# A change to a kernel

A Trainium2 kernel in raw Bass. Each change is traced through the code before it is run; then its result is given, and at the end why.

## The inputs

From the reference program:

~~~python
kernel_name = 'mk_macaron_d1_jaxref_r4_f59096'
_drawn_inputs = setup_inputs
def setup_inputs(seed: int=0):
    np.random.seed(seed)
    _w = jnp.asarray
    def _L0_attn_setup():
        import jax, jax.numpy as jnp
        import numpy as np
        B, S, D = (2, 512, 512)
        HQ = 16
        DH = D // HQ
        key = jax.random.key(seed)
        ks = jax.random.split(key, 9)
        sd = 1.0 / np.sqrt(D)
        return {'x': jax.random.normal(ks[0], (B, S, D), jnp.float32), 'Wq': jax.random.normal(ks[1], (D, D), jnp.float32) * sd, 'bq': jnp.zeros((D,), jnp.float32), 'Wk': jax.random.normal(ks[2], (D, DH), jnp.float32) * sd, 'bk': jnp.zeros((DH,), jnp.float32), 'Wv': jax.random.normal(ks[3], (D, DH), jnp.float32) * sd, 'bv': jnp.zeros((DH,), jnp.float32), 'Wo': jax.random.normal(ks[4], (D, D), jnp.float32) * sd, 'bo': jnp.zeros((D,), jnp.float32)}
    _L0_attn_in = _L0_attn_setup()
    def _L0_ffn_setup():
        import jax, jax.numpy as jnp
        import numpy as np
        TOPK = 6
        CAP = 256
        ROUTE_SCALE = 1.0
        key = jax.random.key(seed)
        k = jax.random.split(key, 6)
        B, T, C = (2, 512, 512)
        E, H, HS = (64, 64, 128)
        std = 0.01
        return {'x': jax.random.normal(k[0], (B, T, C), jnp.float32), 'w_gate': jax.random.normal(k[1], (C, E), jnp.float32) * std, 'w_shared_up': jax.random.normal(k[2], (C, 2 * HS), jnp.float32) * std, 'w_shared_down': jax.random.normal(k[3], (HS, C), jnp.float32) * std, 'w_up': jax.random.normal(k[4], (E, C, 2 * H), jnp.float32) * std, 'w_down': jax.random.normal(k[5], (E, H, C), jnp.float32) * std}
    _L0_ffn_in = _L0_ffn_setup()
    _d = {'L0_attn_x': _L0_attn_in['x'], 'L0_attn_Wq': _L0_attn_in['Wq'], 'L0_attn_bq': _L0_attn_in['bq'], 'L0_attn_Wk': _L0_attn_in['Wk'], 'L0_attn_bk': _L0_attn_in['bk'], 'L0_attn_Wv': _L0_attn_in['Wv'], 'L0_attn_bv': _L0_attn_in['bv'], 'L0_attn_Wo': _L0_attn_in['Wo'], 'L0_attn_bo': _L0_attn_in['bo'], 'L0_ffn_w_gate': _L0_ffn_in['w_gate'], 'L0_ffn_w_shared_up': _L0_ffn_in['w_shared_up'], 'L0_ffn_w_shared_down': _L0_ffn_in['w_shared_down'], 'L0_ffn_w_up': _L0_ffn_in['w_up'], 'L0_ffn_w_down': _L0_ffn_in['w_down']}
    _x0 = _d['L0_attn_x']
    _d['L0_attn_x'] = jax.random.normal(jax.random.fold_in(jax.random.key(seed), 1), (2, 2048, 512), dtype=_x0.dtype)
    del _x0
    return _d
def setup_inputs(seed=0):
    import zlib
    import numpy as np
    out = dict(_drawn_inputs(seed))
    spreads = {'L0_attn_bq': (0.0, 0.8),
     'L0_attn_bk': (0.0, 0.8),
     'L0_attn_bv': (0.0, 0.1),
     'L0_attn_bo': (0.0, 0.1)}
    factors = {'L0_ffn_w_gate': 8.0,
     'L0_ffn_w_shared_up': 8.0,
     'L0_ffn_w_shared_down': 8.0,
     'L0_ffn_w_up': 8.0,
     'L0_ffn_w_down': 8.0}
    for name, (base, spread) in spreads.items():
        noise = np.random.default_rng([zlib.crc32(name.encode()), seed]).standard_normal(out[name].shape)
        drawn = base * np.exp(spread * noise) if base else spread * noise
        out[name] = jnp.asarray(drawn.astype(out[name].dtype))
    for name, factor in factors.items():
        out[name] = (out[name] * factor).astype(out[name].dtype)
    return out
~~~

## The kernel

This version passes the check below. Parts that the changes do not touch are left out, as marked.

~~~python
from contextlib import ExitStack
import concourse.bass as bass
from concourse import mybir
F32 = mybir.dt.float32
F32R = mybir.dt.float32r
BF16 = mybir.dt.bfloat16
U32 = mybir.dt.uint32
ALU = mybir.AluOpType
ACT = mybir.ActivationFunctionType
X = mybir.AxisListType.X
P = 128
B, S, C = 2, 2048, 512
N = B * S
NT = N // P
CK = C // P
E, H, HS = 64, 64, 128
TOPK, CAP = 6, 256
# ... lines 18 to 20 left out
TURN = 4
NTURN = NT // TURN
DH, HQ = 32, 16
HG = 4
QT = 512
STEPS = S // P
CHUNKS = N // QT
GPC = HQ // HG
GROUPS = CHUNKS * GPC
A = 32
def begin(eng, *sems):
    for s in sems:
        eng.sem_inc(s, A)
class Memory:
    def __init__(self, nc, ctx, tag):
        self.nc, self.ctx, self.tag, self.made = nc, ctx, tag, []
    def sb(self, name, shape, dt=F32):
        return self.ctx.enter_context(self.nc.sbuf_tensor(f"{self.tag}_{name}", shape, dt))
    def ps(self, name, shape, dt=F32):
        return self.ctx.enter_context(self.nc.psum_tensor(f"{self.tag}_{name}", shape, dt))
    def sem(self, name):
        self.made.append(self.nc.alloc_semaphore(f"{self.tag}_{name}"))
        return self.made[-1]
# ... lines 44 to 51 left out
        "ident": m.sb("ident", [P, P]),
# ... lines 53 to 61 left out
        "pool_on": m.sem("pool_on"),
# ... lines 63 to 83 left out
            pool.sem_inc(k["pool_on"], 1)
# ... lines 85 to 89 left out
            pool.sem_inc(k["pool_on"], 1)
    return k
def route(nc, tag, k, wts, x_d, xn_d, sums, copy_x):
    w_gate, w_su, w_sd = wts
    RING = 4 * TURN
    x_view = x_d.rearrange("(i t p) c -> i p t c", t=TURN, p=P)
    row_view = xn_d[0:N, :].rearrange("(i t p) c -> i p t c", t=TURN, p=P)
    with ExitStack() as ctx:
# ... lines 98 to 108 left out
        xT = m.sb("xT", [P, 4, CK, P])
# ... lines 110 to 122 left out
        own = m.sb("own", [P, TURN, E])
# ... lines 124 to 127 left out
        slots_f = m.sb("slots", [P, CAP])
        free = m.sb("free", [P, E, HALVES])
        pT = m.ps("pT", [P, 2, CK, P])
# ... lines 131 to 134 left out
        s_w = m.sem("w")
# ... lines 136 to 138 left out
        s_ve = m.sem("ve")
        s_rs = m.sem("rs")
        s_xn = m.sem("xn")
        s_tr = m.sem("tr")
        s_xT = m.sem("xT")
# ... lines 144 to 161 left out
        with nc.Block() as block:
# ... lines 163 to 197 left out
            def _(pool):
# ... lines 199 to 202 left out
                    pool.sem_inc(k["pool_on"], 1)
                    pool.wait_ge(s_xn, A + t - 1)
                    pool.sem_inc(k["pool_on"], 1)
                    pool.tensor_tensor(rstd[:, t % 2:t % 2 + 1], ve[:, t % 2:t % 2 + 1], k["half"][:, :], ALU.pow
                                       ).then_inc(s_rs, 1)
                def one_hots(t):
                    i, j = t // TURN, t % TURN
                    pool.wait_ge(s_pd, A + i + 1)
                    pool.sem_inc(k["pool_on"], 1)
                    pool.wait_ge(s_oh, A + t - 1)
                    pool.sem_inc(k["pool_on"], 1)
                    for q in range(TOPK):
                        ins = pool.tensor_scalar(hot[:, t % 2, q, :], k["place"][:, :], pos[i % 2][:, j, q:q + 1],
# ... lines 216 to 223 left out
            def _(pe):
                begin(pe, s_tr, s_up, s_dn, s_pos, s_oh)
                def transposes(t):
                    pe.wait_ge(s_xn, A + t + 1)
                    pe.wait_ge(s_xT, A + t - 1)
                    for c in range(CK):
                        ins = pe.transpose(pT[:, t % 2, c, :], xn[:, t % RING, c * P:(c + 1) * P], k["ident"][:, :])
                    ins.then_inc(s_tr, 1)
                def products(t):
                    pe.wait_ge(s_xT, A + t + 1)
                    pe.wait_ge(s_hs, A + t - 1)
                    h = t % 2
                    for c in range(CK):
                        pe.matmul(pU[:, h, 2 * HS:2 * HS + E], xT[:, t % 4, c, :], wg[:, c, :], start=c == 0,
                                  stop=c == CK - 1)
                    for o in (0, HS):
                        for c in range(CK):
                            ins = pe.matmul(pU[:, h, o:o + P], wsu[:, c, o:o + HS], xT[:, t % 4, c, :],
                                            start=c == 0, stop=c == CK - 1)
                    ins.then_inc(s_up, 1)
# ... lines 244 to 247 left out
                def positions(i):
                    pe.wait_ge(s_mask, A + i + 1)
                    pe.wait_ge(s_pd, A + i)
                    for j in range(TURN):
# ... lines 252 to 255 left out
                        ins = pe.matmul(o, k["ones"][:, :], cum[:, :], start=False, stop=True)
                    ins.then_inc(s_pos, 1)
                def enter(t):
                    i, j = t // TURN, t % TURN
                    pe.wait_ge(s_hot, A + t + 1)
                    for q in range(TOPK):
                        o = q % 2 * E
                        ins = pe.matmul(pTab[o:o + E, 0:CAP], eq[i % 2][:, j, q, :], hot[:, t % 2, q, :],
# ... lines 264 to 279 left out
                for h in range(HALVES):
                    for e in range(2):
                        ins = pe.matmul(pP[:, h * E:(h + 1) * E], slots_f[:, h * P:(h + 1) * P],
# ... lines 283 to 311 left out
            def _(dve):
# ... lines 313 to 343 left out
                def select(i):
# ... lines 345 to 351 left out
                    dve.tensor_reduce(wsum[:, :], v8[:, :, 0:TOPK], X, ALU.add).then_inc(s_sel, 1)
# ... lines 353 to 361 left out
                def picks(i):
# ... lines 363 to 369 left out
                    dve.tensor_tensor(own[:, :, :], sc[i % 3][:, :, :], mask[:, :, :], ALU.mult).then_inc(s_sel, 1)
                    with nc.allow_low_precision(reason="counts up to 32 are exact in bfloat16"):
                        dve.tensor_reduce(msum[:, :], mask[:, :, :].rearrange("p j e -> p e j"), X,
                                          ALU.add).then_inc(s_sel, 1)
# ... lines 374 to 377 left out
                def place(i):
                    base = A + 1 + i * 16
                    dve.wait_ge(s_pos, A + i + 1)
                    dve.tensor_tensor(
                        eqp[:, :, :, :], eq[i % 2][:, :, :, :],
                        pP[:, 0:TURN * E].rearrange("p (j e) -> p j e", e=E).unsqueeze(2)
                        .to_broadcast([P, TURN, TOPK, E]), ALU.mult).then_inc(s_sel, 1)
                    dve.wait_ge(s_sel, base + 14)
                    dve.tensor_tensor(cum[:, :], cum[:, :], msum[:, :], ALU.add).then_inc(s_sel, 1)
                    dve.wait_ge(s_sel, base + 15)
                    dve.wait_ge(s_hot, A + (i - 1) * TURN)
                    dve.tensor_reduce(pos[i % 2][:, :, :], eqp[:, :, :, :], X, ALU.add).then_inc(s_pd, 1)
# ... lines 390 to 412 left out
                dve.wait_ge(s_oh, A + NT)
# ... lines 414 to 422 left out
def experts(nc, tag, k, w_up, w_down, xn_d, sums):
    PAIRS = E // 2
    Q = 2 * HALVES
    RING = 4
    up_view = w_up.rearrange("(g a) (p c) h -> g p a c h", a=2, p=P)
    down_view = w_down.rearrange("(g a) h c -> g (a h) c", a=2)
    with ExitStack() as ctx:
# ... lines 430 to 433 left out
        xT = [m.sb(f"xT{b}", [P, CK, 2, CAP]) for b in range(2)]
# ... lines 435 to 438 left out
        pT = m.ps("pT", [P, 2, 512])
# ... lines 440 to 442 left out
        s_w = m.sems("w", 2)
        s_wd = m.sems("wd", 2)
        s_add = m.sems("add", 2)
# ... lines 446 to 457 left out
        with nc.Block() as block:
            @block.sync
            def _(sp):
                begin(sp, *s_w, *s_wd)
                for e in range(PAIRS):
                    sp.wait_ge(s_up, A + e - 1)
                    for a in range(2):
                        sp.dma_start(wup[e % 2][:, a, :, :], up_view[e, :, a, :, :]).then_inc(s_w[e % 2], 16)
                    sp.wait_ge(s_dn[1], A + (e - 1) * HALVES)
                    sp.dma_start(wdn[e % 2][:, :], down_view[e, :, :]).then_inc(s_wd[e % 2], 16)
                for b in range(2):
                    sp.wait_ge(s_w[b], A + 32 * PAIRS // 2)
                    sp.wait_ge(s_wd[b], A + 16 * PAIRS // 2)
            @block.gpsimd
            def _(pool):
                def gather(e):
                    if e >= RING:
                        pool.wait_ge(s_ea, A + (e - RING + 1) * HALVES)
                        pool.sem_inc(k["pool_on"], 1)
                        pool.wait_ge(s_ed, A + (e - RING + 1) * HALVES)
                        pool.sem_inc(k["pool_on"], 1)
# ... lines 479 to 484 left out
                def add_rows(e):
                    for a in range(2):
# ... lines 487 to 490 left out
                        pool.sem_inc(k["pool_on"], 1)
                        if e > 0:
                            pool.wait_ge(s_add[a], e * (16 * HALVES))
                            pool.sem_inc(k["pool_on"], 1)
                        for h in range(HALVES):
                            pool.indirect_dma_start(
                                sums[a], bass.IndirectOffsetOnAxis(ap=k["table"][:, 2 * e + a, h:h + 1], axis=0),
                                res[e % 2][:, a, h, :], None, compute_op=ALU.add, bounds_check=N + P - 1,
                                oob_is_err=True).then_inc(s_add[a], 16)
# ... lines 500 to 504 left out
                for a in range(2):
                    pool.wait_ge(s_add[a], PAIRS * (16 * HALVES))
                    pool.sem_inc(k["pool_on"], 1)
            @block.tensor
            def _(pe):
                begin(pe, s_tr, s_up, *s_dn)
                def gathered(e):
                    pe.wait_ge(s_g[e % RING], (e // RING + 1) * (16 * Q))
                    for a in range(2):
                        for half in range(2):
# ... lines 515 to 518 left out
                            for c in (2 * half, 2 * half + 1):
                                for h in range(HALVES):
                                    o = (c % 2) * CAP + h * P
                                    t = pe.transpose(pT[:, half, o:o + P],
                                                     rows[e % RING][:, a * HALVES + h, c:C:CK],
                                                     k["ident"][:, :])
                            t.then_inc(s_tr, 1)
                def up(e):
                    b = e % 2
                    pe.wait_ge(s_w[b], A + (e // 2 + 1) * 32)
# ... lines 529 to 531 left out
                    for v in range(2):
                        for c in range(CK):
                            for a in range(2):
                                t = pe.matmul(pU[b][a * H:(a + 1) * H, v, :], wup[b][:, a, c, v * H:(v + 1) * H],
                                              xT[b][:, c, a, :], start=c == 0, stop=c == CK - 1)
                    t.then_inc(s_up, 1)
                def down(e):
# ... lines 539 to 541 left out
                    for h in range(HALVES):
                        pe.wait_ge(s_ea, A + (e - 1) * HALVES + (h + 1))
                        pe.wait_ge(s_ed, A + (e - 1) * HALVES + (h + 1))
                        for a in range(2):
                            own = slice(a * H, (a + 1) * H)
                            pe.matmul(pD[:, h, a, :], hid[b][own, h * P:(h + 1) * P], wdn[b][own, :],
# ... lines 548 to 556 left out
            def _(act):
                begin(act, s_ca, s_sg, s_ea)
                def gathered(e, a):
                    act.wait_ge(s_tr, A + e * 4 + (2 * a + 1))
                    act.wait_ge(s_up, A + e - 1)
                    act.activation(xT[e % 2][:, 0:2, a, :], pT[:, 0, :].rearrange("p (c n) -> p c n", c=2),
                                   ACT.Copy).then_inc(s_ca, 1)
# ... lines 564 to 567 left out
                def weighted(e):
                    if e > 1:
                        act.wait_ge(s_add[0], (e - 1) * (16 * HALVES))
                    act.wait_ge(s_g[e % RING], (e // RING + 1) * (16 * Q))
                    for h in range(HALVES):
                        act.wait_ge(s_dn[0], A + e * HALVES + (h + 1))
                        act.activation(res[e % 2][:, 0, h, :], pD[:, h, 0, :], ACT.Copy,
                                       scale=rows[e % RING][:, h, C + 2 * e:C + 2 * e + 1]).then_inc(s_ea, 1)
# ... lines 576 to 584 left out
            def _(dve):
                begin(dve, s_cd, s_gs, s_hid, s_ed)
                def gathered(e, a):
                    dve.wait_ge(s_tr, A + e * 4 + (2 * a + 2))
                    dve.wait_ge(s_up, A + e - 1)
                    dve.tensor_copy(xT[e % 2][:, 2:4, a, :], pT[:, 1, :].rearrange("p (c n) -> p c n", c=2)
# ... lines 591 to 597 left out
                def weighted(e):
                    if e > 1:
                        dve.wait_ge(s_add[1], (e - 1) * (16 * HALVES))
                    dve.wait_ge(s_g[e % RING], (e // RING + 1) * (16 * Q))
                    for h in range(HALVES):
                        dve.wait_ge(s_dn[1], A + e * HALVES + (h + 1))
                        dve.tensor_scalar(res[e % 2][:, 1, h, :], pD[:, h, 1, :],
                                          rows[e % RING][:, HALVES + h, C + 2 * e + 1:C + 2 * e + 2], None, ALU.mult
# ... lines 606 to 616 left out
def combine(nc, tag, sums, out):
    with ExitStack() as ctx:
        m = Memory(nc, ctx, tag)
        RING = 3
        got = [[m.sb(f"got{b}{a}", [P, TURN, C]) for a in range(2)] for b in range(RING)]
        s_g = m.sems("g", RING)
        s_add = m.sem("add")
        s_out = m.sems("out", RING)
        out_view = out.rearrange("b (i p) c -> p (b i) c", p=P)
        with nc.Block() as block:
            @block.vector
            def _(dve):
                begin(dve, s_add)
                for i in range(NTURN):
                    b = i % RING
                    dve.wait_ge(s_g[b], A + (i // RING + 1) * 32)
                    dve.tensor_tensor(got[b][0][:, :, :], got[b][0][:, :, :], got[b][1][:, :, :], ALU.add
                                      ).then_inc(s_add, 1)
            @block.sync
            def _(sp):
                begin(sp, *s_out, *s_g)
                def load(i):
                    b = i % RING
                    sp.wait_ge(s_out[b], A + i // RING * 16)
                    for a in range(2):
                        src = sums[a][i * (TURN * P):(i + 1) * (TURN * P), :].rearrange("(t p) c -> p t c", p=P)
                        sp.dma_start(got[b][a][:, :, :], src).then_inc(s_g[b], 16)
                def store(i):
                    sp.wait_ge(s_add, A + i + 1)
                    sp.dma_start(out_view[:, i * TURN:(i + 1) * TURN, :], got[i % RING][0][:, :, :]
                                 ).then_inc(s_out[i % RING], 16)
                for i in range(RING):
                    load(i)
                for i in range(NTURN):
                    store(i)
                    if i + RING < NTURN:
                        load(i + RING)
                for b in range(RING):
                    sp.wait_ge(s_out[b], A + 16 * len(range(b, NTURN, RING)))
def project(nc, tag, k, w, q_d, kT, v_sb, sums, xb_d):
    wq, bq, wk, bk, wv, bv, wo, bo = w
    NORM = 3
    RING = 4
    scale = float(DH) ** -0.5
# ... lines 661 to 680 stand in the diff
        k32 = m.sb("k32", [P, QT])
# ... lines 682 to 688 stand in the diff
        s_g = m.sems("g", RING)
        s_xo = m.sems("xo", RING)
        s_add = m.sem("add")
        s_st = m.sem("st")
        s_ve = m.sem("ve")
        s_rs = m.sem("rs")
# ... lines 695 to 704 stand in the diff
        s_vb = m.sem("vb")
        s_kh = m.sem("kh")
        s_kl = m.sem("kl")
        s_q = m.sems("q", 2)
        q_view = q_d.rearrange("(c g l p) n -> c g l p n", c=CHUNKS, g=GPC, l=2)
        def slots(slot, extra=1):
            for t in range(NT + extra * TURN):
                slot(t, t // TURN, t % TURN, t // TURN % 2)
        def comes(t):
            return 0 <= t < NT
        with nc.Block() as block:
            @block.sync
            def _(sp):
# ... lines 718 to 730 stand in the diff
                        src = sums[a][i * (TURN * P):(i + 1) * (TURN * P), :].rearrange("(t p) c -> p t c", p=P)
                        sp.dma_start(got[i % RING][a][:, :, :], src).then_inc(s_g[i % RING], 16)
                def store_x(i):
                    sp.wait_ge(s_xb, A + (i + 1) * TURN)
                    dst = xb_d[i * (TURN * P):(i + 1) * (TURN * P), :].rearrange("(t p) c -> p t c", p=P)
                    sp.dma_start(dst, got[i % RING][0][:, :, :]).then_inc(s_xo[i % RING], 16)
                def store_q(c):
                    for g in range(GPC):
                        sp.wait_ge(s_hi, A + c * GPC + (g + 1))
                        sp.dma_start(q_view[c, g, 0, :, :], qhi[g % 2][:, :].bitcast(F32)).then_inc(s_q[g % 2], 16)
                        sp.wait_ge(s_lo, A + c * GPC + (g + 1))
                        sp.dma_start(q_view[c, g, 1, :, :], qlo[g % 2][:, :].bitcast(F32)).then_inc(s_q[g % 2], 16)
                for i in range(3):
                    load(i)
                for i in range(NTURN):
                    if i + 3 < NTURN:
                        load(i + 3)
                    if i > 0:
                        store_q(i - 1)
                    store_x(i)
                store_q(NTURN - 1)
                for b in range(RING):
                    sp.wait_ge(s_xo[b], A + 16 * NTURN // RING)
                for b in range(2):
# ... lines 755 to 761 stand in the diff
                    pool.tensor_tensor(rstd[:, n:n + 1], ve[:, n:n + 1], k["half"][:, 0:1], ALU.pow
                                       ).then_inc(s_rs, 1)
# ... lines 764 to 812 stand in the diff
                    act.activation(q32[g % 2][:, :], pQ[:, g % 2, :], ACT.Identity, scale=scale,
                                   bias=bqs[:, g:g + 1]).then_inc(s_q32, 1)
                    act.wait_ge(s_q32, A + i * GPC + (g + 1))
                    act.wait_ge(s_q[g % 2], A + (i * 2 + g // 2) * 32)
                    act.activation(qhi[g % 2][:, :], q32[g % 2][:, :], ACT.Copy).then_inc(s_hi, 1)
                def keys(i):
                    act.wait_ge(s_pk, A + i + 1)
                    act.activation(kT[0:3 * DH, bass.ds(i * QT, QT)], pK[0:3 * DH, :], ACT.Identity,
                                   bias=bk_sb[0:3 * DH, :]).then_inc(s_kh, 1)
# ... lines 822 to 845 stand in the diff
                    dve.wait_ge(s_g[i % RING], A + (i // RING + 1) * 32)
                    dve.tensor_tensor(x_tile(t), x_tile(t), got[i % RING][1][:, j, :], ALU.add).then_inc(s_add, 1)
                def moments(t, j):
                    dve.wait_ge(s_add, A + t + 1)
                    dve.sem_inc(k["dve_on"], 1)
                    dve.bn_stats(stats[:, j, :], x_tile(t)).then_inc(s_st, 1)
                def aggregate(t, j):
                    dve.wait_ge(s_st, A + t * 2 + 1)
                    dve.sem_inc(k["dve_on"], 1)
                    dve.bn_aggr(mv[:, j, :], stats[:, j, :]).then_inc(s_st, 1)
                def variance(t, j):
                    dve.wait_ge(s_st, A + t * 2 + 2)
                    dve.tensor_scalar(ve[:, j:j + 1], mv[:, j, 1:2], EPS, None, ALU.add).then_inc(s_ve, 1)
                def normalise(t, j):
                    dve.wait_ge(s_rs, A + t + 1)
# ... lines 861 to 878 stand in the diff
                    dve.tensor_tensor(part, k32[2 * DH:3 * DH, :], part.bitcast(F32), ALU.subtract).then_inc(s_kl, 1)
                def slot(t, i, j, b):
                    n = (j - NORM) % TURN
                    new, old, done = comes(t), comes(t - 1), comes(t - NORM)
                    if new:
                        add_sums(t, i, j)
                    if old:
                        moments(t - 1, (j - 1) % TURN)
                    if done:
# ... lines 888 to 910 stand in the diff
    with ExitStack() as ctx:
        m = Memory(nc, ctx, tag)
        kT = m.sb("kT", [P, N], F32R)
        v_sb = m.sb("v", [P, NT, DH])
        project(nc, tag + "p", k, w, q_d, kT, v_sb, sums, xb_d)
        PROBS = 4
        HALF = HG * QT // 2
        BLOCKS = S // 512
        UNITS = HG * HG
        ITEMS = UNITS * BLOCKS
        AT_HEAD = 3
        AT_STEP = (4, 5, 4, 5, 4, 5, 4, 5, 4, 4, 4, 5, 4, 4, 0, 0)
        OUT_STEPS = (4, 6, 10, 12)
        RECIPROCALS = (5, 7, 9, 11)
        wo_sb = m.sb("wo", [P, GPC, C])
        qT = [m.sb(f"qT{g}", [P, HG, QT], F32R) for g in range(GPC)]
        shift = m.sb("shift", [P, HG, HG, DH])
        mx = m.sb("mx", [P, UNITS, BLOCKS])
        prob = [m.sb(f"prob{b}", [P, HG * QT]) for b in range(PROBS)]
        pair = [m.sb(f"pair{b}", [P, HG * QT]) for b in range(2)]
        o_new = m.sb("o_new", [P, QT])
        o_n = [m.sb(f"o_n{g}", [P, QT]) for g in range(GPC)]
        d_sb = m.sb("d", [P, QT])
        xo = m.sb("xo", [P, HG, C])
        pS = m.ps("pS", [P, 3, 512])
        pO = m.ps("pO", [P, QT])
        pD = m.ps("pD", [P, QT])
        pM = m.ps("pM", [P, 3, 512])
        s_wo = m.sem("wo")
        s_q = m.sems("q", GPC)
        s_xl = m.sem("xl")
        s_xs = m.sem("xs")
        s_init = m.sem("init")
        s_sc = m.sem("sc")
        s_ex = m.sem("ex")
        s_pv = m.sem("pv")
        s_pair = m.sem("pair")
        s_sum = m.sem("sum")
        s_dc = m.sem("dc")
        s_rec = m.sem("rec")
        s_oc = m.sem("oc")
        s_on = m.sem("on")
        s_mp = m.sem("mp")
# ... lines 954 to 974 left out
        with nc.Block() as block:
            @block.sync
            def _(sp):
                begin(sp, s_wo, *s_q, s_xl, s_xs)
                view = q_d.rearrange("(c g l h d) n -> c g l d h n", c=CHUNKS, g=GPC, l=2, h=HG)
                def load(c, g):
                    for row, low in ((0, 0), (1, 1), (2, 0)):
                        src = view[bass.ds(c, 1), g, low, :, :, :].rearrange("c d h n -> (c d) h n")
                        sp.dma_start(qT[g][row * DH:(row + 1) * DH, :, :].bitcast(F32), src).then_inc(s_q[g], 16)
# ... lines 984 to 988 left out
                def load_x(c):
                    sp.dma_start(xo[:, :, :], xb_view[bass.ds(c, 1), :, :, :].rearrange("c p t n -> (c p) t n")
                                 ).then_inc(s_xl, 16)
                def store_x(c):
                    sp.wait_ge(s_mr, A + items_before(c + 1, 2))
                    sp.dma_start(xo_view[bass.ds(c, 1), :, :, :].rearrange("c p t n -> (c p) t n"), xo[:, :, :]
                                 ).then_inc(s_xs, 16)
                    sp.wait_ge(s_xs, A + 16 * (c + 1))
                def next_chunk(c):
                    for g in range(GPC):
                        sp.wait_ge(s_pv, A + (GPC * (c - 1) + (g + 1)) * STEPS)
# ... lines 1000 to 1012 left out
                for g in range(GPC):
                    sp.wait_ge(s_q[g], A + 48 * CHUNKS)
                sp.wait_ge(s_wo, A + 16)
            @block.gpsimd
            def _(pool):
                begin(pool, s_pair, s_on)
                def add_pair(G, n):
                    for f in range(2):
                        pool.wait_ge(s_ex, A + G * (STEPS * HG) + (4 * (2 * n + 1) + 2 * (f + 1)))
                        pool.sem_inc(k["pool_on"], 1)
                        if f == 0:
                            pool.wait_ge(s_sum, A + G * (STEPS // 2) + (n - 1))
                            pool.sem_inc(k["pool_on"], 1)
                        part = slice(f * HALF, (f + 1) * HALF)
                        pool.tensor_tensor(pair[n % 2][:, part], prob[2 * n % PROBS][:, part],
                                           prob[(2 * n + 1) % PROBS][:, part], ALU.add).then_inc(s_pair, 1)
                def normalise(c, g):
                    G = GPC * c + g
                    pool.wait_ge(s_oc, A + G + 1)
                    pool.sem_inc(k["pool_on"], 1)
                    pool.wait_ge(s_rec, A + (G + 1) * 4)
                    pool.sem_inc(k["pool_on"], 1)
                    if g == 0 and not (isinstance(c, int) and c == 0):
                        pool.wait_ge(s_mr, A + items_before(c, 2))
                        pool.sem_inc(k["pool_on"], 1)
# ... lines 1038 to 1049 left out
            def _(act):
                begin(act, s_ex, s_dc, s_sha)
                def exponential(G, t, h):
                    act.wait_ge(s_sc, A + G * (STEPS * HG) + (4 * t + h + 1))
                    if h == 0:
                        act.wait_ge(s_pv, A + G * STEPS + (t - PROBS + 1))
                        act.wait_ge(s_pair, A + G * STEPS + 2 * ((t - PROBS) // 2 + 1))
                    at = (HG * t + h) % 3
                    act.activation(prob[t % PROBS][:, h * QT:(h + 1) * QT], pS[:, at, :], ACT.Exp).then_inc(s_ex, 1)
                def copy_shift(G, g, h):
                    if h == 2:
                        act.wait_ge(s_x, A + G + 1)
                    act.activation(qT[g][3 * DH:4 * DH, h, :], pM[h * DH:(h + 1) * DH, 2, :], ACT.Copy
                                   ).then_inc(s_sha, 1)
                def copy_d(G):
                    act.wait_ge(s_sum, A + (G + 1) * (STEPS // 2))
                    act.wait_ge(s_on, A + G)
                    act.activation(d_sb[:, :], pD[:, :], ACT.Copy).then_inc(s_dc, 1)
                def body(c, batch):
                    for g in range(GPC):
                        G = GPC * c + g
# ... lines 1071 to 1088 left out
            def _(pe):
# ... lines 1090 to 1113 left out
                def output(base, r, c, t):
# ... lines 1115 to 1117 left out
                    for g in range(GPC):
                        ins = pe.matmul(pM[:, r % 3, :], o_n[g][:, t * P:(t + 1) * P], wo_sb[:, g, :],
                                        start=g == 0, stop=g == GPC - 1)
                    ins.then_inc(s_mp, 1)
                def transposed_shifts(G):
                    pe.wait_ge(s_shift, A + G + 1)
                    for t in range(HG):
                        ins = pe.transpose(pM[:, 2, t * P:(t + 1) * P],
                                           shift[:, t, :, :].rearrange("p h d -> p (h d)"), k["ident"][:, :])
                    ins.then_inc(s_x, 1)
                def values(G, t, batch):
                    pe.wait_ge(s_ex, A + G * (STEPS * HG) + HG * (t + 1))
                    if t == 0:
                        pe.wait_ge(s_oc, A + G)
                    for h in range(HG):
                        ins = pe.matmul(pO[h * DH:(h + 1) * DH, :], v_sb[:, batch * STEPS + t, :],
                                        prob[t % PROBS][:, h * QT:(h + 1) * QT], start=t == 0, stop=t == STEPS - 1)
                    ins.then_inc(s_pv, 1)
                def denominators(G, n):
# ... lines 1137 to 1139 left out
                    for h in range(HG):
                        ins = pe.matmul(pD[h * DH:(h + 1) * DH, :], k["ones32"][:, :],
                                        pair[n % 2][:, h * QT:(h + 1) * QT], start=n == 0, stop=n == STEPS // 2 - 1)
                    ins.then_inc(s_sum, 1)
                def group(c, g, batch):
                    G = GPC * c + g
# ... lines 1146 to 1153 left out
                    if not last:
                        pe.wait_ge(s_q[nxt], A + 48 * (c + (2 if nxt == 0 else 1)))
# ... lines 1156 to 1185 left out
                pe.wait_ge(s_q[0], A + 48)
# ... lines 1187 to 1198 left out
            def _(dve):
# ... lines 1200 to 1204 left out
                def output(base, r, c, t):
                    dve.wait_ge(s_mp, A + base + r + 1)
                    dve.wait_ge(s_xl, A + 16 * (c + 1))
                    dve.tensor_tensor(xo[:, t, :], xo[:, t, :], pM[:, r % 3, :], ALU.add).then_inc(s_mr, 1)
                def make_shifts(G, done):
                    dve.wait_ge(s_mr, A + done)
                    whole = pM[:, 1, 0:UNITS]
                    dve.tensor_reduce(whole, mx[:, :, :], X, ALU.max, negate=True).then_inc(s_mx, 1)
# ... lines 1213 to 1230 left out
                def group(c, g):
                    G = GPC * c + g
# ... lines 1233 to 1288 left out
_OUTS = [((B, S, C), 'float32')]
def kernel(**inputs):
# ... lines 1291 to 1305 left out
    got = tuple(r.results[0][f"out_{i}_dram"] for i in range(len(_OUTS)))
    return got[0]
~~~

## The check

Each version is built for the chip and then run in the instruction-level simulator with its race detector on. The run must end, and the outputs must be finite and agree with the reference within bounds. A version can fail by a data race, a semaphore race, a deadlock, NaN or inf, wrong values, a read of memory that it has not written, or a refusal by the build. The simulator fills memory that was never written with NaN and refuses most reads of bytes that still belong to an earlier tile.

## Change 1, to the kernel above

~~~diff
--- before.py
+++ after.py
@@ -661,20 +661,25 @@
     with ExitStack() as ctx:
         m = Memory(nc, ctx, tag)
         wq_sb = m.sb("wq", [P, CK, C])
-        wk_sb = m.sb("wk", [P, CK, 3, DH])
-        wv_sb = m.sb("wv", [P, CK, DH])
+        wqh = m.sb("wqh", [P, CK, C], F32R)
+        wql = m.sb("wql", [P, CK, C], F32R)
+        wkv = m.sb("wkv", [P, CK, 4, DH])
+        wkvh = m.sb("wkvh", [P, CK, 4 * DH], F32R)
+        wkvl = m.sb("wkvl", [P, CK, 4 * DH], F32R)
         bo_sb = m.sb("bo", [P, C])
         bq_sb = m.sb("bq", [P, GPC])
         bqs = m.sb("bqs", [P, GPC])
         bk_sb = m.sb("bk", [P, 1])
-        bv_sb = m.sb("bv", [P, DH])
+        bv_sb = m.sb("bv", [P, 1])
         got = [[m.sb(f"got{b}{a}", [P, TURN, C]) for a in range(2)] for b in range(RING)]
         stats = m.sb("stats", [P, TURN, 6])
         mv = m.sb("mv", [P, TURN, 2])
         ve = m.sb("ve", [P, TURN])
         rstd = m.sb("rstd", [P, TURN])
         xn = m.sb("xn", [P, TURN, C])
-        xT = [m.sb(f"xT{b}", [P, CK, QT]) for b in range(2)]
+        xh = [m.sb(f"xh{b}", [P, CK, QT], F32R) for b in range(2)]
+        xl = [m.sb(f"xl{b}", [P, CK, QT], F32R) for b in range(2)]
+        vT = m.sb("vT", [P, QT])
         q32 = [m.sb(f"q32{b}", [P, QT]) for b in range(2)]
         qhi = [m.sb(f"qhi{b}", [P, QT], F32R) for b in range(2)]
         qlo = [m.sb(f"qlo{b}", [P, QT], F32R) for b in range(2)]
@@ -682,7 +687,7 @@
         pT = m.ps("pT", [P, 2, CK, P])
         pQ = m.ps("pQ", [P, 2, QT])
         pK = m.ps("pK", [P, QT])
-        pV = m.ps("pV", [P, 2, 512])
+        pV = m.ps("pV", [P, TURN, DH])
         s_w = m.sem("w")
         s_one = m.sem("one")
         s_bq = m.sem("bq")
@@ -695,10 +700,14 @@
         s_xn = m.sem("xn")
         s_xb = m.sem("xb")
         s_tr = m.sem("tr")
-        s_xT = m.sem("xT")
+        s_wh = m.sem("wh")
+        s_wl = m.sem("wl")
+        s_xh = m.sem("xh")
+        s_xl = m.sem("xl")
         s_pq = m.sem("pq")
         s_pv = m.sem("pv")
         s_pk = m.sem("pk")
+        s_vT = m.sem("vT")
         s_q32 = m.sem("q32")
         s_hi = m.sem("hi")
         s_lo = m.sem("lo")
@@ -718,13 +727,13 @@
                 begin(sp, s_w, *s_q, *s_g, *s_xo)
                 sp.dma_start(wq_sb[:, :, :], wq.rearrange("(k p) n -> p k n", p=P)).then_inc(s_w, 16)
                 for r in range(3):
-                    sp.dma_start(wk_sb[:, :, r, :], wk.rearrange("(k p) n -> p k n", p=P)).then_inc(s_w, 16)
+                    sp.dma_start(wkv[:, :, r, :], wk.rearrange("(k p) n -> p k n", p=P)).then_inc(s_w, 16)
                     sp.dma_start(bk_sb[r * DH:(r + 1) * DH, :], bk.rearrange("(n a) -> n a", a=1)).then_inc(s_w, 16)
-                sp.dma_start(wv_sb[:, :, :], wv.rearrange("(k p) n -> p k n", p=P)).then_inc(s_w, 16)
+                sp.dma_start(wkv[:, :, 3, :], wv.rearrange("(k p) n -> p k n", p=P)).then_inc(s_w, 16)
                 for g in range(GPC):
                     sp.dma_start(bq_sb[:, g:g + 1], bq[g * P:(g + 1) * P].rearrange("(n a) -> n a", a=1)).then_inc(s_w, 16)
                 sp.dma_start(bo_sb[:, :], bo.rearrange("(a n) -> a n", a=1).to_broadcast([P, C])).then_inc(s_w, 16)
-                sp.dma_start(bv_sb[:, :], bv.rearrange("(a n) -> a n", a=1).to_broadcast([P, DH])).then_inc(s_w, 16)
+                sp.dma_start(bv_sb[3 * DH:4 * DH, :], bv.rearrange("(n a) -> n a", a=1)).then_inc(s_w, 16)
                 def load(i):
                     sp.wait_ge(s_xo[i % RING], A + i // RING * 16)
                     for a in range(2):
@@ -755,7 +764,19 @@
                     sp.wait_ge(s_q[b], A + 32 * GROUPS // 2)
             @block.gpsimd
             def _(pool):
-                begin(pool, s_rs)
+                begin(pool, s_rs, s_xb, s_lo)
+                def output_bias(t):
+                    pool.wait_ge(s_xn, A + t + 1)
+                    pool.sem_inc(k["pool_on"], 1)
+                    tile = got[t // TURN % RING][0][:, t % TURN, :]
+                    pool.tensor_tensor(tile, tile, bo_sb[:, :], ALU.add).then_inc(s_xb, 1)
+                def query_low(i, g):
+                    pool.wait_ge(s_hi, A + i * GPC + (g + 1))
+                    pool.sem_inc(k["pool_on"], 1)
+                    pool.wait_ge(s_q[g % 2], A + (i * 2 + g // 2) * 32)
+                    pool.sem_inc(k["pool_on"], 1)
+                    pool.tensor_tensor(qlo[g % 2][:, :], q32[g % 2][:, :], qhi[g % 2][:, :].bitcast(F32),
+                                       ALU.subtract).then_inc(s_lo, 1)
                 def rsqrt(t, n):
                     pool.wait_ge(s_ve, A + t + 1)
                     pool.sem_inc(k["pool_on"], 1)
@@ -764,49 +785,58 @@
                 def slot(t, i, j, b):
                     if comes(t - NORM):
                         rsqrt(t - NORM, (j - NORM) % TURN)
-                slots(slot)
+                    if comes(t - NORM - 1):
+                        output_bias(t - NORM - 1)
+                    if comes(t - TURN - 1):
+                        query_low((t - TURN - 1) // TURN, (j - 1) % TURN)
+                pool.wait_ge(s_w, A + 14 * 16)
+                pool.sem_inc(k["pool_on"], 1)
+                slots(slot, 2)
             @block.tensor
             def _(pe):
                 begin(pe, s_tr, s_pq, s_pv, s_pk)
                 def transposes(t, j):
                     pe.wait_ge(s_xn, A + t + 1)
-                    pe.wait_ge(s_xT, A + t - 1)
+                    pe.wait_ge(s_xl, A + t - 1)
                     for c in range(CK):
                         ins = pe.transpose(pT[:, j % 2, c, :], xn[:, j, c * P:(c + 1) * P], k["ident"][:, :])
                     ins.then_inc(s_tr, 1)
+                def products(out, high, low, b):
+                    for c in range(CK):
+                        pe.matmul(out, high[:, c, :], xh[b][:, c, :], start=c == 0, stop=False)
+                        pe.matmul(out, high[:, c, :], xl[b][:, c, :], start=False, stop=False)
+                        ins = pe.matmul(out, low[:, c, :], xh[b][:, c, :], start=False, stop=c == CK - 1)
+                    return ins
                 def queries(i, g, b):
-                    if g == 0:
-                        pe.wait_ge(s_xT, A + (i + 1) * TURN)
                     pe.wait_ge(s_q32, A + i * GPC + (g - 1))
-                    for c in range(CK):
-                        ins = pe.matmul(pQ[:, g % 2, :], wq_sb[:, c, g * P:(g + 1) * P], xT[b][:, c, :],
-                                        start=c == 0, stop=c == CK - 1)
-                    ins.then_inc(s_pq, 1)
-                def values(t, j, b):
-                    pe.wait_ge(s_vb, A + t - 1)
-                    for c in range(CK):
-                        ins = pe.matmul(pV[:, j % 2, 0:DH], xT[b][:, c, j * P:(j + 1) * P], wv_sb[:, c, :],
-                                        start=c == 0, stop=c == CK - 1)
+                    own = slice(g * P, (g + 1) * P)
+                    products(pQ[:, g % 2, :], wqh[:, :, own], wql[:, :, own], b).then_inc(s_pq, 1)
+                def keys(i, b):
+                    pe.wait_ge(s_xl, A + (i + 1) * TURN)
+                    pe.wait_ge(s_kh, A + i * 2)
+                    pe.wait_ge(s_vT, A + i)
+                    products(pK[:, :], wkvh, wkvl, b).then_inc(s_pk, 1)
+                def values(i):
+                    pe.wait_ge(s_vT, A + i + 1)
+                    pe.wait_ge(s_vb, A + i)
+                    for j in range(TURN):
+                        ins = pe.transpose(pV[:, j, :], vT[0:DH, j * P:(j + 1) * P], k["ident"][0:DH, 0:DH])
                     ins.then_inc(s_pv, 1)
-                def keys(i, b):
-                    pe.wait_ge(s_kh, A + i * 2)
-                    for c in range(CK):
-                        ins = pe.matmul(pK[0:3 * DH, :], wk_sb[:, c, :, :].rearrange("p r d -> p (r d)"),
-                                        xT[b][:, c, :], start=c == 0, stop=c == CK - 1)
-                    ins.then_inc(s_pk, 1)
                 def slot(t, i, j, b):
                     if comes(t):
                         transposes(t, j)
                     if comes(t - TURN):
+                        if j == 0:
+                            keys(i - 1, 1 - b)
                         queries(i - 1, j, 1 - b)
-                        values(t - TURN, j, 1 - b)
-                        if j == TURN - 1:
-                            keys(i - 1, 1 - b)
-                pe.wait_ge(s_w, A + 14 * 16)
+                        if j == 2:
+                            values(i - 1)
+                pe.wait_ge(s_wh, A + 2)
+                pe.wait_ge(s_wl, A + 2)
                 slots(slot)
             @block.scalar
             def _(act):
-                begin(act, s_xT, s_q32, s_hi, s_kh, s_bq)
+                begin(act, s_wh, s_xh, s_q32, s_hi, s_kh, s_vT, s_bq)
                 def queries(i, g):
                     act.wait_ge(s_pq, A + i * GPC + (g + 1))
                     act.wait_ge(s_lo, A + i * GPC + (g - 1))
@@ -822,24 +852,30 @@
                     act.wait_ge(s_kl, A + i)
                     act.activation(k32[2 * DH:3 * DH, :], pK[2 * DH:3 * DH, :], ACT.Identity,
                                    bias=bk_sb[2 * DH:3 * DH, :]).then_inc(s_kh, 1)
+                    act.wait_ge(s_pv, A + i)
+                    act.activation(vT[0:DH, :], pK[3 * DH:4 * DH, :], ACT.Identity, bias=bv_sb[3 * DH:4 * DH, :]
+                                   ).then_inc(s_vT, 1)
                 def slot(t, i, j, b):
                     if comes(t):
                         act.wait_ge(s_tr, A + t + 1)
                         if j == 0:
-                            act.wait_ge(s_pk, A + i - 1)
-                        act.activation(xT[b][:, :, j * P:(j + 1) * P], pT[:, j % 2, :, :], ACT.Copy
-                                       ).then_inc(s_xT, 1)
+                            act.wait_ge(s_pq, A + (i - 1) * GPC)
+                        act.activation(xh[b][:, :, j * P:(j + 1) * P], pT[:, j % 2, :, :], ACT.Copy
+                                       ).then_inc(s_xh, 1)
                     if comes(t - TURN):
+                        if j == 0:
+                            keys(i - 1)
                         queries(i - 1, j)
-                        if j == TURN - 1:
-                            keys(i - 1)
                 act.wait_ge(s_w, A + 14 * 16)
+                act.activation(wkvh[:, :, :], wkv[:, :, :, :].rearrange("p c r d -> p c (r d)"), ACT.Copy
+                               ).then_inc(s_wh, 1)
+                act.activation(wqh[:, :, :], wq_sb[:, :, :], ACT.Copy).then_inc(s_wh, 1)
                 act.activation(bqs[:, :], bq_sb[:, :], ACT.Copy, scale=scale).then_inc(s_bq, 1)
                 act.wait_ge(s_bq, A + 1)
                 slots(slot)
             @block.vector
             def _(dve):
-                begin(dve, s_add, s_st, s_ve, s_xn, s_xb, s_vb, s_lo, s_kl, s_one)
+                begin(dve, s_add, s_st, s_ve, s_xn, s_vb, s_wl, s_xl, s_kl, s_one)
                 def x_tile(t):
                     return got[t // TURN % RING][0][:, t % TURN, :]
                 def add_sums(t, i, j):
@@ -861,18 +897,16 @@
                     dve.wait_ge(s_tr, A + t - TURN + 1)
                     dve.tensor_scalar(xn[:, j, :], x_tile(t), mv[:, j, 0:1], rstd[:, j:j + 1],
                                       ALU.subtract, ALU.mult).then_inc(s_xn, 1)
-                def output_bias(t):
-                    dve.wait_ge(s_xn, A + t + 1)
-                    dve.tensor_tensor(x_tile(t), x_tile(t), bo_sb[:, :], ALU.add).then_inc(s_xb, 1)
-                def query_low(i, g):
-                    dve.wait_ge(s_hi, A + i * GPC + (g + 1))
-                    dve.wait_ge(s_q[g % 2], A + (i * 2 + g // 2) * 32)
-                    dve.tensor_tensor(qlo[g % 2][:, :], q32[g % 2][:, :], qhi[g % 2][:, :].bitcast(F32),
-                                      ALU.subtract).then_inc(s_lo, 1)
-                def values(t, j):
-                    dve.wait_ge(s_pv, A + t + 1)
-                    dve.tensor_tensor(v_sb[:, bass.ds(t, 1), :].rearrange("p a d -> p (a d)"),
-                                      pV[:, j % 2, 0:DH], bv_sb[:, :], ALU.add).then_inc(s_vb, 1)
+                def split(t, i, j, b):
+                    dve.wait_ge(s_xh, A + t + 1)
+                    if j == 0:
+                        dve.wait_ge(s_pq, A + (i - 1) * GPC)
+                    own = slice(j * P, (j + 1) * P)
+                    dve.tensor_tensor(xl[b][:, :, own], pT[:, j % 2, :, :], xh[b][:, :, own].bitcast(F32), ALU.subtract
+                                      ).then_inc(s_xl, 1)
+                def values(i):
+                    dve.wait_ge(s_pv, A + i + 1)
+                    dve.tensor_copy(v_sb[:, i * TURN:(i + 1) * TURN, :], pV[:, :, :]).then_inc(s_vb, 1)
                 def key_low(i):
                     dve.wait_ge(s_kh, A + i * 2 + 2)
                     part = kT[2 * DH:3 * DH, bass.ds(i * QT, QT)]
@@ -888,23 +922,24 @@
                         normalise(t - NORM, n)
                     if old:
                         aggregate(t - 1, (j - 1) % TURN)
-                    if comes(t - 2 * TURN):
-                        values(t - 2 * TURN, j)
-                    if comes(t - 2 * TURN):
-                        query_low(i - 2, j)
+                    if new:
+                        split(t, i, j, b)
                     if old:
                         variance(t - 1, (j - 1) % TURN)
-                    if done:
-                        output_bias(t - NORM)
-                    if j == TURN - 1 and comes(t - 2 * TURN):
-                        key_low(i - 2)
+                    if j == 1 and comes(t - TURN):
+                        key_low(i - 1)
+                    if j == 3 and comes(t - TURN):
+                        values(i - 1)
                 dve.memset(kT[3 * DH:4 * DH, :].bitcast(F32), 0.0).then_inc(s_one, 1)
                 dve.wait_ge(s_one, A + 1)
                 dve.memset(kT[3 * DH:3 * DH + 2, :].bitcast(F32), 1.0).then_inc(s_one, 1)
-                dve.wait_ge(s_w, A + 14 * 16)
-                slots(slot, 2)
-                dve.wait_ge(s_xb, A + NT)
+                dve.wait_ge(s_wh, A + 2)
+                for whole, high, low in ((wkv[:, :, :, :].rearrange("p c r d -> p c (r d)"), wkvh, wkvl),
+                                         (wq_sb[:, :, :], wqh, wql)):
+                    dve.tensor_tensor(low[:, :, :], whole, high[:, :, :].bitcast(F32), ALU.subtract).then_inc(s_wl, 1)
+                slots(slot)
                 dve.wait_ge(s_kl, A + NTURN)
+                dve.wait_ge(s_vb, A + NTURN)
                 dve.wait_ge(s_one, A + 2)
 def attention(nc, tag, k, w, q_d, sums, xb_d, x_out):
     wo = w[6]
~~~

### Trace

1. Hunks in order.
- Buffers: `wq_sb` is joined by `wqh`, `wql`. `wkv`, `wkvh`, `wkvl` replace `wk_sb`, `wv_sb`. `bv_sb` becomes [P,1]. `xh`, `xl` replace `xT`, and `vT` is new.
- PSUM: `pV` shrinks from [P,2,512] to [P,TURN,DH].
- Semaphores: `s_xT` goes; `s_wh`, `s_wl`, `s_xh`, `s_xl`, `s_vT` come.
- SP: weight DMAs land in `wkv` slices, and bv lands in partitions 96 to 127.
- Pool: takes `output_bias` and `query_low`, waits on `s_w`, and runs two extra turns.
- PE: three-product float32r matmuls, `keys` first in a turn, and `values` as four transposes of `vT`.
- ACT: rounds the weights, writes `xh`, and writes `vT` in `keys`.
- DVE: loses `output_bias` and `query_low`, gains `split` and the weight lows, moves `values` and `key_low`, and drops from `slots(slot, 2)` to `slots(slot)`.

2. Space. Per partition in project: 24 KiB for wq and its halves, 6 for the wkv set, 2 for bo, 64 for `got`, 8 for `xn`, 32 for `xh`/`xl`, 2 for `vT`, 12 for the q buffers, 2 for `k32`, and 20 for `kT` and `v_sb`. That is about 172 KiB against about 208 usable. The shared constants are partly left out, so the total cannot be closed exactly, but 36 KiB remains for them. PSUM: pT 2 banks, pQ 2, pK 1, pV at most 1, so 6 of 8.

3. Weight count. DMAs on `s_w` are 1 (wq) + 3×2 (wk, bk) + 1 (wv) + 4 (bq) + 1 (bo) + 1 (bv) = 14, matching `A + 14 * 16`. ACT waits for it, then increments `s_wh` twice. DVE waits for `s_wh` at A+2 before reading `wkv`, `wq_sb` and the highs, so it is ordered behind the DMAs through ACT. PE waits for both `s_wh` and `s_wl` at A+2. Pool reads `bo_sb` after its own `s_w` wait. Each weight byte has a writer before its first reader.

4. Begins. Here every incremented semaphore whose waits count from A needs A=32 from its own engine. Pool has `s_rs, s_xb, s_lo`; ACT has `s_wh, s_xh, s_q32, s_hi, s_kh, s_vT, s_bq`; DVE has `s_add, s_st, s_ve, s_xn, s_vb, s_wl, s_xl, s_kl, s_one`; PE has `s_tr, s_pq, s_pv, s_pk`. All increments of such semaphores on these four engines match these lists.

5. Operands. Pool's `output_bias` and `query_low` touch only `got`, `bo_sb`, `q32`, `qhi`, `qlo`, all SBUF, so the ban on GpSimd reaching PSUM is not touched. `split` on DVE has one PSUM input (`pT`) and one SBUF input, within the Trainium skill's PSUM rule of at most one PSUM tensor input. `vT[0:DH]` is read against `ident[0:DH, 0:DH]`, giving [128,32] in `pV[:, j, :]`, with shapes consistent. The ACT write of `vT` reads partitions 96 to 127 with its bias on the same ones, where the bv DMA writes.

6. First trips of the DVE slot. With NORM=3, at t=0 `new` is true while `old` and `done` are false. DVE issues `add_sums(0)`, then `split(0, 0, 0, 0)`. The question is whether what `split(0)` waits for can come about while DVE stands there. Its first line is `dve.wait_ge(s_xh, A + t + 1)`, so s_xh ≥ 33. Begin leaves it at 32.

7. Who raises `s_xh` to 33: ACT slot 0, by the copy into `xh[0]`. Before that stands `act.wait_ge(s_tr, A + t + 1)`, s_tr ≥ 33. The `s_pq` wait there is for 28 and passes once PE has begun. So ACT needs the first PE transpose.

8. Who raises `s_tr` to 33: PE slot 0, `transposes(0)`. Its wait on `s_xl` is for 31 and passes; its wait `pe.wait_ge(s_xn, A + t + 1)` asks for 33. The earlier waits on `s_wh` and `s_wl` are for 34 and are met, because DVE and ACT do that work before `slots`.

9. Who raises `s_xn` to 33: only `normalise(0)` on DVE, with `.then_inc(s_xn, 1)`. It is issued under `if done: normalise(t - NORM, n)`, first at t=3. The call order on DVE is slot 0 (`split(0)`), slot 1, slot 2, slot 3 (`normalise(0)`). The Trainium skill's PSUM page gives VectorE's queue as strict FIFO, and a wait holds the engine's stream. Nothing after `split(0)`'s wait is reached.

10. Could the slot index be shifted somewhere? `slots` calls `slot(t, t // TURN, t % TURN, t // TURN % 2)` with no lag, and the call reads `split(t, i, j, b)` under `if new`, where `new` is `comes(t)`. No other engine increments `s_xn` or `s_xh`. At a middle trip, t=8, the pattern would be the same: `split(8)` needs `normalise(8)`, issued at slot 11. The cycle is DVE `split(0)` → ACT copy → PE transpose → DVE `normalise(0)`.

11. The old DVE code had no such cycle: `values(t - 2 * TURN, j)` and `query_low(i - 2, j)` waited on work eight tiles behind. The new `split` follows the transposes of the same t, while the DVE slot runs three tiles ahead of normalisation.

12. Remaining places. Pool `query_low` at t=5 gives i=0, g=0, and at t=36 gives i=7, g=3, inside the 40 slots. PE `keys(i-1)` waits `s_kh` at A+2(i-1) and `s_vT` at A+(i-1), both from the previous turn. ACT overwrites `vT` after `s_pv` reaches A+i, which closes its reuse. DVE `values` last runs at t=35 with i-1=7. No race is visible there, and none would be reached.

13. Weighing. Build operands look legal, though acceptance of a float32r output on Pool is not stated by the Trainium skill. The cycle in steps 6 to 9 holds on every schedule and is met at the first tile, before any output exists. The forecast is a deadlock with DVE held on `s_xh`.

Verdict before the run: it deadlocks (chance of passing: 3 in 100).

### Result

The version deadlocked.

~~~text
DeadlockException: Deadlock detected!
simulate(): machine quiescent with 5 timeline(s) still parked — deadlock:
  Core 0: DVE waits for ACT, ACT waits for PE, PE waits for DVE.
  The program has branches, so an instruction said to be still to come may never run.
  Core 0: DVE is stuck at I-8727 (EventSemaphore, just before kernel.py:905): attentionp_xh (Sem123) is 32 and must be >= 33. ACT I-8397 (Activation, kernel.py:863) would add 1, but comes 1 instruction after I-8396, where ACT is stuck; 31 more instructions would add to it.
  Core 0: ACT is stuck at I-8396 (EventSemaphore, just before kernel.py:863): attentionp_tr (Sem120) is 32 and must be >= 33. PE I-7610 (Matmult, kernel.py:802) would add 1, but comes 4 instructions after I-7606, where PE is stuck; 31 more instructions would add to it.
  Core 0: PE is stuck at I-7606 (EventSemaphore, just before kernel.py:802): attentionp_xn (Sem118) is 32 and must be >= 33. DVE I-8760 (TensorScalarPtr, kernel.py:898) would add 1, but comes 20 instructions after I-8727, where DVE is stuck; 31 more instructions would add to it.
  Core 0: PL is stuck at I-7246 (EventSemaphore, just before kernel.py:783): attentionp_ve (Sem116) is 32 and must be >= 33. DVE I-8740 (TensorScalarPtr, kernel.py:894) would add 1, but comes 8 instructions after I-8727, where DVE is stuck; 31 more instructions would add to it.
  ... the rest is left out
~~~

## Trying a fix

Steps 6 to 9 found it: `attentionp_xh`, `attentionp_tr` and `attentionp_xn`, each 32 against 33, are their `split(0)`, copy and transpose. The same lead blocks `key_low`, `values` and Pool's `query_low`, ahead of `normalise(4)` and `rsqrt(4)`; all need later slots.

~~~diff
--- before.py
+++ after.py
@@ -788,6 +788,6 @@
                     if comes(t - NORM - 1):
                         output_bias(t - NORM - 1)
-                    if comes(t - TURN - 1):
-                        query_low((t - TURN - 1) // TURN, (j - 1) % TURN)
+                    if comes(t - 2 * TURN):
+                        query_low(i - 2, j)
                 pool.wait_ge(s_w, A + 14 * 16)
                 pool.sem_inc(k["pool_on"], 1)
@@ -923,12 +923,12 @@
                     if old:
                         aggregate(t - 1, (j - 1) % TURN)
-                    if new:
-                        split(t, i, j, b)
+                    if done:
+                        split(t - NORM, (t - NORM) // TURN, n, (t - NORM) // TURN % 2)
                     if old:
                         variance(t - 1, (j - 1) % TURN)
-                    if j == 1 and comes(t - TURN):
-                        key_low(i - 1)
-                    if j == 3 and comes(t - TURN):
-                        values(i - 1)
+                    if n == 1 and comes(t - NORM - TURN):
+                        key_low((t - NORM) // TURN - 1)
+                    if n == 3 and comes(t - NORM - TURN):
+                        values((t - NORM) // TURN - 1)
                 dve.memset(kT[3 * DH:4 * DH, :].bitcast(F32), 0.0).then_inc(s_one, 1)
                 dve.wait_ge(s_one, A + 1)
@@ -938,5 +938,5 @@
                                          (wq_sb[:, :, :], wqh, wql)):
                     dve.tensor_tensor(low[:, :, :], whole, high[:, :, :].bitcast(F32), ALU.subtract).then_inc(s_wl, 1)
-                slots(slot)
+                slots(slot, 2)
                 dve.wait_ge(s_kl, A + NTURN)
                 dve.wait_ge(s_vb, A + NTURN)
~~~

Each `split` now follows its own `normalise`. `key_low(0)` moves to slot 8 and `values(0)` to 10, after `normalise(4)` at 7; Pool's `query_low(0, 0)` at 8 follows `rsqrt(4)` at 7. The last calls, `values(7)` at 38 and `query_low(7, 3)` at 39, fit the 40 slots. No buffer grows. The risks are values or a race in code the first run never reached, and left-out lines; the wait chains look closed. Chance of passing: 85 in 100.

The patched version passed the check.

The run confirms the patched order under the simulator; it was not run on a chip, and no hunk was tested alone. The patch cures the cycles and keeps the split products. It gives up the early issue of `split`, `key_low`, `values` and `query_low`. The cause puts `values` "ahead of `normalise(4)`": `values(0)` stood after it in slot 7, and what blocked it were `normalise(5)` and `normalise(6)`, slots 8 and 9.

## Why change 1 failed

The rule, from the code and the strict queue order that the Trainium skill's PSUM page gives for VectorE, is that an engine must not wait for something that depends on its own later instruction. Before the change `s_xT` was raised by ACT alone and DVE had no part in the copy of `pT`; its `values` and `query_low` ran `2 * TURN` slots behind.

The same rule decides the calls that the first cycle hid, none of which was run alone. `key_low(0)` in slot 5 needs `keys(0)`, and so `s_xl` at 36 and `normalise(3)` in slot 6. On Pool, `query_low(0, 0)` in slot 5 needs ACT's slot 4, whose copy needs `rsqrt(4)` in Pool's slot 7. `values(0)` in slot 7 needs PE's slot 6, and so `normalise(6)` in slot 9.

A chip would hang too: the Trainium skill's page on debugging hangs names unsatisfiable semaphore waits as a cause.

The trace in hindsight. The forecast of a deadlock was right, by the real cause, and steps 6 to 9 decided it. Step 12 tested Pool's `query_low` and DVE's `values` for their range and missed that both wait for work that ACT or PE issues behind the copy or the transposes of a tile not yet normalised; it did not test `key_low(0)` at slot 5. The patched version has none of these cycles. Step 2 left the shared constants unsummed and step 13 left float32r on Pool open; this program was built and simulated, so the builder accepted both.

To carry over. When work moves to another engine or to an earlier slot of a software pipeline, trace for every new wait which slot of the waiting engine issues the instruction it finally depends on, and require that instruction to come earlier. After one cycle is found, test the other moved calls the same way.
